# A change to a kernel

A Trainium2 kernel in raw Bass. Each change is traced through the code before it is run; then its result is given, and at the end why.

## The inputs

From the reference program:

~~~python
kernel_name = 'mk_conv_preact_d2_conv_nhwc16_8150a6'
_drawn_inputs = setup_inputs
def setup_inputs(seed: int = 0):
    np.random.seed(seed)
    _w = jnp.asarray
    def _rec_inputs():
        import jax
        import jax.numpy as jnp
        _gk = jax.random.key(seed)
        x = -7.109e-05 + 0.9999 * jax.random.normal(jax.random.fold_in(_gk, 1), (64, 256, 256, 16), jnp.float32)
        return x
    x = _rec_inputs()
    def _L0_conv_setup():
        import jax, jax.numpy as jnp
        import numpy as np
        from jax import lax
        N, H, W, C = (64, 256, 256, 16)
        O, K = (16, 3)
        key = jax.random.key(seed)
        k_in, k_u, k_v, k_w = jax.random.split(key, 4)
        u = jax.random.normal(k_u, (O, K), dtype=jnp.float32) * np.sqrt(2.0 / (O + K)).astype(np.float32)
        v = jax.random.normal(k_v, (O, K), dtype=jnp.float32) * np.sqrt(2.0 / (O + K)).astype(np.float32)
        w = jax.random.normal(k_w, (O, C), dtype=jnp.float32) * np.sqrt(2.0 / (O + C)).astype(np.float32)
        b = jnp.zeros((O,), dtype=jnp.float32)
        inputs = jax.random.normal(k_in, (N, H, W, C), dtype=jnp.float32)
        return {'inputs': inputs, 'u': u, 'v': v, 'w': w, 'b': b}
    _L0_conv_all = _L0_conv_setup()
    _L0_conv_in = {k: v for k, v in _L0_conv_all.items() if k in ('u', 'v', 'w', 'b', )}
    del _L0_conv_all
    def _L1_conv_setup():
        import jax, jax.numpy as jnp
        import numpy as np
        from jax import lax
        N, H, W, C = (64, 256, 256, 16)
        O, K = (16, 3)
        key = jax.random.key(seed)
        k_in, k_u, k_v, k_w = jax.random.split(key, 4)
        u = jax.random.normal(k_u, (O, K), dtype=jnp.float32) * np.sqrt(2.0 / (O + K)).astype(np.float32)
        v = jax.random.normal(k_v, (O, K), dtype=jnp.float32) * np.sqrt(2.0 / (O + K)).astype(np.float32)
        w = jax.random.normal(k_w, (O, C), dtype=jnp.float32) * np.sqrt(2.0 / (O + C)).astype(np.float32)
        b = jnp.zeros((O,), dtype=jnp.float32)
        inputs = jax.random.normal(k_in, (N, H, W, C), dtype=jnp.float32)
        return {'inputs': inputs, 'u': u, 'v': v, 'w': w, 'b': b}
    _L1_conv_all = _L1_conv_setup()
    _L1_conv_in = {k: v for k, v in _L1_conv_all.items() if k in ('u', 'v', 'w', 'b', )}
    del _L1_conv_all
    return {
        "x": x,
        "L0_conv_u": _L0_conv_in["u"],
        "L0_conv_v": _L0_conv_in["v"],
        "L0_conv_w": _L0_conv_in["w"],
        "L0_conv_b": _L0_conv_in["b"],
        "L1_conv_u": _L1_conv_in["u"],
        "L1_conv_v": _L1_conv_in["v"],
        "L1_conv_w": _L1_conv_in["w"],
        "L1_conv_b": _L1_conv_in["b"],
    }
def setup_inputs(seed=0):
    import zlib
    import numpy as np
    out = dict(_drawn_inputs(seed))
    spreads = {'L0_conv_b': (0.0, 0.1), 'L1_conv_b': (0.0, 0.1)}
    factors = {}
    for name, (base, spread) in spreads.items():
        noise = np.random.default_rng([zlib.crc32(name.encode()), seed]).standard_normal(out[name].shape)
        drawn = base * np.exp(spread * noise) if base else spread * noise
        out[name] = jnp.asarray(drawn.astype(out[name].dtype))
    for name, factor in factors.items():
        out[name] = (out[name] * factor).astype(out[name].dtype)
    return out
~~~

## The kernel

This version passes the check below.

~~~python
from contextlib import ExitStack
import numpy as np
import concourse.bass as bass
from concourse import mybir
IMAGES, H, W, C = 64, 256, 256, 16
P = 128
Q = 32
QUADS = 4
EPS = 1e-5
GN_GROUPS = 8
TAPS = 3
SIDES = 2
PAIRS = W // 2
SLOTS = PAIRS // QUADS
EACH = 8
ROUNDS = SLOTS // EACH
HQ = H // QUADS
HALVES = 2
HP = H + 2
HQP = HQ + 2
WIDE = EACH * HQ
ROW = W * C
BANK = 512
COUNT = H * W * 2
NTAP = SIDES * TAPS
FOLDS = 2 * ROUNDS - 1
FOLD = EACH // 2
PRM = Q * (1 + SIDES + TAPS) + 1
CST = Q * (SIDES + SIDES + 1) + 2
TURNS = HALVES * ROUNDS + 1
HALO0, HALO1 = 2 * (QUADS - 1), QUADS
ODDS_SUM, ODDS_PAD = 1, 2
EVENS_SUM = 2
HOOK_AFTER = 2
def freed(f):
    return slice(max(EACH * f - 1, 0), SLOTS if f == ROUNDS - 1 else EACH * (f + 1) - 1)
def freed_with(k):
    return next(f for f in range(ROUNDS) if k < freed(f).stop)
def round_of(y, p, f):
    before = ROUNDS * (2 * p - (p > 0)) if y == 0 else ROUNDS * (2 * p + 2 - (p == IMAGES - 1))
    return before + f
def small_products():
    order = [("sum", 0, 0)]
    for p in range(IMAGES + 1):
        if p < IMAGES:
            order.append(("bias", 0, p))
        if p:
            order.append(("bias", 1, p - 1))
        if p < IMAGES:
            order.append(("sum", 1, p))
        if p + 1 < IMAGES:
            order.append(("sum", 0, p + 1))
    return {key: n for n, key in enumerate(order)}
MINI = small_products()
def norms_before(y, p):
    return 2 * p + y
def squares_at(kind, p):
    if kind == "odds":
        return ROUNDS * (2 * p + 2) + (ROUNDS - 1 if p + 1 < IMAGES else 0)
    return ROUNDS * (2 * p + 1)
def build(nc, x, params, consts, out):
    fp32 = mybir.dt.float32
    ALU = mybir.AluOpType
    ACT = mybir.ActivationFunctionType
    AX = mybir.AxisListType
    x_rows = x.rearrange("n (g a) (q w) c -> n a g q (w c)", a=HALVES, q=QUADS)
    out_rows = out.rearrange("n (g a) (q w) c -> n a g q (w c)", a=HALVES, q=QUADS)
    with ExitStack() as ctx:
        def sb(name, shape):
            return ctx.enter_context(nc.sbuf_tensor(name, shape, fp32))
        def sem(name):
            return ctx.enter_context(nc.semaphore(name))
        raw = sb("raw", [P, HALVES, ROW])
        N0 = sb("evens", [P, PAIRS + 1, HQP])
        T1 = [sb(f"odds{i}", [P, SLOTS + 1, HP]) for i in range(2)]
        T2 = sb("result", [P, QUADS, EACH, HQ])
        pixels = sb("pixels", [P, HALVES, ROW])
        R = sb("relu", [P, QUADS, WIDE])
        fold = sb("fold", [P, QUADS, FOLD * HQ])
        junk = sb("junk", [P, QUADS, WIDE + HQ])
        par = [sb(f"parameters{y}", [P, PRM]) for y in range(2)]
        cst = sb("constants", [P, CST])
        w_plain = [sb("weights0", [P, (2 * NTAP + 2) * Q]), sb("weights1", [P, (NTAP + 1) * Q])]
        w0 = sb("scaled0", [P, (2 * NTAP + 2) * Q])
        w1 = [sb(f"scaled1{i}", [P, (NTAP + 1) * Q]) for i in range(2)]
        mixed = sb("mixed", [P, SIDES, Q])
        zeros = sb("zeros", [P, PAIRS + 1])
        acc = [sb(f"partial{y}", [P, ROUNDS]) for y in range(2)]
        acc_relu = sb("partial_relu", [P, ROUNDS])
        sums = [sb(f"sums{y}", [P, 2]) for y in range(2)]
        mom = [sb(f"moments{y}", [P, 2]) for y in range(2)]
        center = [mom[y][:, 0:1] for y in range(2)]
        small = [sb(f"small{y}", [P, 4]) for y in range(2)]
        scale = sb("scale", [P, 2])
        edge = sb("edge", [P, 1])
        bias = sb("bias", [P, 2])
        ps_y = ctx.enter_context(nc.psum_tensor("ps_y", [P, QUADS, BANK], fp32))
        ps_x = ctx.enter_context(nc.psum_tensor("ps_x", [P, QUADS, BANK], fp32))
        perm = cst[:, 0:SIDES * Q].rearrange("p (s m) -> p s m", s=SIDES)
        keep_side = cst[:, SIDES * Q:2 * SIDES * Q].rearrange("p (s m) -> p s m", s=SIDES)
        same_group = cst[:, 2 * SIDES * Q:(2 * SIDES + 1) * Q]
        keep = cst[:, CST - 2:CST - 1]
        drop = cst[:, CST - 1:CST]
        const_in = sem("const_in")
        zeros_set = sem("zeros_set")
        build_step = sem("build_step")
        image_in = [sem(f"image_in{a}") for a in range(HALVES)]
        image_out = [sem(f"image_out{a}") for a in range(HALVES)]
        turned_in = sem("turned_in")
        halo0 = sem("halo0")
        halo1 = sem("halo1")
        reduced0 = sem("reduced0")
        reduced1 = sem("reduced1")
        norm_step = sem("norm_step")
        rooted = sem("rooted")
        scaled0 = sem("scaled0")
        scaled1 = sem("scaled1")
        padded0 = sem("padded0")
        padded1 = sem("padded1")
        y_filled = sem("y_filled")
        x_filled = sem("x_filled")
        mini_filled = sem("mini_filled")
        mini_read = sem("mini_read")
        inverted = sem("inverted")
        added = sem("added")
        squared = sem("squared")
        relued = sem("relued")
        folded = sem("folded")
        turned_out = sem("turned_out")
        block = ctx.enter_context(nc.Block())
        @block.sync
        def _(sp):
            for y in range(2):
                sp.dma_start(par[y][:], params[y]).then_inc(const_in, 16)
            sp.dma_start(cst[:], consts).then_inc(const_in, 16)
            def load(p, f, a):
                if p >= IMAGES:
                    return
                if p:
                    sp.wait_ge(turned_in, TURNS * (p - 1) + (TURNS if f == ROUNDS - 1 else HALVES * (f + 1)))
                if ROUNDS * p + f:
                    sp.wait_ge(image_in[a], 16 * (ROUNDS * p + f))
                part = slice(Q * freed(f).start, Q * freed(f).stop)
                sp.dma_start(raw[:, a, :].rearrange("p (q y) -> p q y", q=QUADS)[:, :, part],
                             x_rows[p, a][:, :, part]).then_inc(image_in[a], 16)
            def store(p, f, a):
                if p < 0:
                    return
                sp.wait_ge(turned_out, HALVES * (ROUNDS * p + f) + a + 1)
                if ROUNDS * p + f:
                    sp.wait_ge(image_out[a], 16 * (ROUNDS * p + f))
                part = slice(Q * EACH * f, Q * EACH * (f + 1))
                sp.dma_start(out_rows[p, a][:, :, part],
                             pixels[:, a, :].rearrange("p (q y) -> p q y", q=QUADS)[:, :, part]
                             ).then_inc(image_out[a], 16)
            def pass_on(n, loaded, stored):
                if n:
                    sp.wait_ge(x_filled, n)
                load(*loaded)
                sp.wait_ge(y_filled, n + 1)
                store(*stored)
            for p in range(2):
                for f in range(ROUNDS):
                    for a in range(HALVES):
                        if p == 0 or f < ROUNDS - 1 or a == 0:
                            load(p, f, a)
            for p in range(IMAGES + 1):
                if p < IMAGES:
                    pass_on(round_of(0, p, 0), (p + 1, 3, 1), (p - 2, 1, 1))
                    pass_on(round_of(0, p, 1), (p + 2, 0, 0), (p - 2, 2, 0))
                    pass_on(round_of(0, p, 2), (p + 2, 0, 1), (p - 2, 2, 1))
                    pass_on(round_of(0, p, 3), (p + 2, 1, 0), (p - 2, 3, 0))
                else:
                    store(p - 2, 1, 1)
                    store(p - 2, 2, 0)
                    store(p - 2, 2, 1)
                    store(p - 2, 3, 0)
                if p:
                    pass_on(round_of(1, p - 1, 0), (p + 2, 1, 1), (p - 2, 3, 1))
                    pass_on(round_of(1, p - 1, 1), (p + 2, 2, 0), (p - 1, 0, 0))
                    pass_on(round_of(1, p - 1, 2), (p + 2, 2, 1), (p - 1, 0, 1))
                    pass_on(round_of(1, p - 1, 3), (p + 2, 3, 0), (p - 1, 1, 0))
                else:
                    load(p + 2, 1, 1)
                    load(p + 2, 2, 0)
                    load(p + 2, 2, 1)
                    load(p + 2, 3, 0)
            store(IMAGES - 1, 1, 1)
            for f in (2, 3):
                for a in range(HALVES):
                    store(IMAGES - 1, f, a)
            for a in range(HALVES):
                sp.wait_ge(image_out[a], 16 * ROUNDS * IMAGES)
        @block.gpsimd
        def _(pool):
            nc.gpsimd.memset(zeros[:], 0.0).then_inc(zeros_set, 1)
            def chunk(d):
                return N0[:, 1:1 + PAIRS, 1:1 + HQ].rearrange("p (q k) h -> p q k h", q=QUADS)[
                    :, :, FOLD * d:FOLD * (d + 1), :]
            def halo_of_evens(p):
                pool.wait_ge(turned_in, TURNS * (p + 1))
                pool.wait_ge(folded, FOLDS * (p + 1))
                for r in range(QUADS - 1):
                    above, below = slice(Q * r, Q * (r + 1)), slice(Q * (r + 1), Q * (r + 2))
                    if r:
                        pool.wait_ge(halo0, HALO0 * p + 2 * r)
                    nc.gpsimd.tensor_copy(N0[above, :, 1 + HQ], N0[below, :, 1]).then_inc(halo0, 1)
                    pool.wait_ge(halo0, HALO0 * p + 2 * r + 1)
                    nc.gpsimd.tensor_copy(N0[below, :, 0], N0[above, :, HQ]).then_inc(halo0, 1)
            def halo_of_odds(p):
                pool.wait_ge(added, round_of(0, p, 0) + 1)
                pool.wait_ge(halo0, HALO0 * (p + 1))
                t = T1[p % 2]
                for q in range(QUADS):
                    of = (q + 1) % QUADS
                    if q:
                        pool.wait_ge(halo1, HALO1 * p + q)
                    nc.gpsimd.tensor_copy(t[Q * q:Q * (q + 1), SLOTS, 1:1 + H],
                                          t[Q * of:Q * (of + 1), 0, 1:1 + H]).then_inc(halo1, 1)
            def folds(p):
                to = fold[:].rearrange("p q (k h) -> p q k h", h=HQ)
                for d in range(1, 2 * ROUNDS):
                    pool.wait_ge(turned_in, TURNS * p + HALVES * (freed_with(FOLD * d + FOLD - 1) + 1))
                    if d == 1:
                        if p:
                            pool.wait_ge(reduced0, p)
                            pool.wait_ge(halo1, HALO1 * p)
                    else:
                        pool.wait_ge(folded, FOLDS * p + d - 1)
                    nc.gpsimd.tensor_tensor(to, chunk(0) if d == 1 else to, chunk(d), ALU.add).then_inc(folded, 1)
            folds(0)
            halo_of_evens(0)
            for p in range(IMAGES):
                halo_of_odds(p)
                if p + 1 < IMAGES:
                    folds(p + 1)
                    halo_of_evens(p + 1)
        @block.tensor
        def _(pe):
            def group_sums(y, p):
                n = MINI["sum", y, p]
                pe.wait_ge(reduced1 if y else reduced0, p + 1)
                if n:
                    pe.wait_ge(mini_read, n)
                for q in range(QUADS):
                    for r in range(QUADS):
                        done = nc.tensor.matmul(ps_x[Q * q:Q * (q + 1), r, 0:2], same_group[Q * r:Q * (r + 1), :],
                                                sums[y][Q * r:Q * (r + 1), :], start=True, stop=True)
                done.then_inc(mini_filled, 1)
            def bias_product(y, p):
                n = MINI["bias", y, p]
                pe.wait_ge(scaled1 if y else scaled0, p + 1)
                pe.wait_ge(mini_read, n)
                weights = w1[p % 2] if y else w0
                for q in range(QUADS):
                    done = nc.tensor.matmul(ps_x[Q * q:Q * (q + 1), 0, 0:1],
                                            weights[0:Q, NTAP * Q:(NTAP + 1) * Q], center[y][0:Q, :],
                                            start=True, stop=True)
                done.then_inc(mini_filled, 1)
            def wrap_pair(t, side, i):
                at, part = NTAP + 2 + t, slice(0, Q)
                for r in range(QUADS):
                    rows = slice(Q * r, Q * (r + 1))
                    done = nc.tensor.matmul(ps_y[part, r, 0:HQ], w0[rows, at * Q:(at + 1) * Q],
                                            N0[rows, side, i:i + HQ],
                                            start=False, stop=False, skip_group_check=True)
                if t == 1:
                    for r in range(QUADS):
                        rows = slice(Q * r, Q * (r + 1))
                        done = nc.tensor.matmul(ps_y[part, r, 0:HQ], w0[rows, (NTAP + 1) * Q:(NTAP + 2) * Q],
                                                center[0][rows, :].to_broadcast([Q, HQ]),
                                                start=False, stop=False, skip_group_check=True)
                return done
            def conv0(p, f):
                n = round_of(0, p, f)
                if n:
                    pe.wait_ge(relued, n)
                if f == 0:
                    pe.wait_ge(scaled0, p + 1)
                    pe.wait_ge(padded0, p + 1)
                    pe.wait_ge(halo0, HALO0 * (p + 1))
                for t in range(NTAP):
                    side, i = t // TAPS, t % TAPS
                    for q in range(QUADS):
                        for r in range(QUADS):
                            k = SLOTS * q + EACH * f + side
                            rows, part = slice(Q * r, Q * (r + 1)), slice(Q * q, Q * (q + 1))
                            if f or q:
                                done = nc.tensor.matmul(ps_y[part, r, :], w0[rows, t * Q:(t + 1) * Q],
                                                        N0[rows, k:k + EACH, i:i + HQ],
                                                        start=(t == 0), stop=(t == NTAP - 1))
                            else:
                                nc.tensor.matmul(ps_y[part, r, HQ:WIDE], w0[rows, t * Q:(t + 1) * Q],
                                                 N0[rows, k + 1:k + EACH, i:i + HQ],
                                                 start=(t == 0), stop=False, skip_group_check=True)
                    if f == 0:
                        done = wrap_pair(t, side, i)
                    if t == HOOK_AFTER and f == 0:
                        if n:
                            pe.wait_ge(added, n)
                        bias_product(0, p)
                done.then_inc(y_filled, 1)
                if n:
                    pe.wait_ge(added, n)
                if f == 0:
                    pe.wait_ge(mini_read, MINI["bias", 0, p] + 1)
                for side in range(SIDES):
                    for q in range(QUADS):
                        for r in range(QUADS):
                            k = SLOTS * q + EACH * f + side
                            done = nc.tensor.matmul(ps_x[Q * q:Q * (q + 1), r, :], perm[Q * r:Q * (r + 1), side, :],
                                                    N0[Q * r:Q * (r + 1), k:k + EACH, 1:1 + HQ],
                                                    start=(side == 0), stop=(side == SIDES - 1))
                done.then_inc(x_filled, 1)
            def conv1(p, f):
                n = round_of(1, p, f)
                t1 = T1[p % 2]
                pe.wait_ge(relued, n)
                if f == 0:
                    pe.wait_ge(scaled1, p + 1)
                    pe.wait_ge(padded1, p + 1)
                    pe.wait_ge(added, round_of(0, p, ROUNDS - 1) + 1)
                    pe.wait_ge(halo1, HALO1 * (p + 1))
                last_mini = -1
                for t in range(NTAP):
                    side, i = t // TAPS, t % TAPS
                    for r in range(QUADS):
                        for q in range(QUADS):
                            k = EACH * f + side
                            done = nc.tensor.matmul(ps_y[Q * r:Q * (r + 1), q, :],
                                                    w1[p % 2][Q * q:Q * (q + 1), t * Q:(t + 1) * Q],
                                                    t1[Q * q:Q * (q + 1), k:k + EACH, HQ * r + i:HQ * (r + 1) + i],
                                                    start=(t == 0), stop=(t == NTAP - 1))
                    if t == HOOK_AFTER:
                        if f == 0:
                            pe.wait_ge(added, n)
                            bias_product(1, p)
                            last_mini = MINI["bias", 1, p]
                        if f == ODDS_SUM and p + 1 < IMAGES:
                            pe.wait_ge(added, n)
                            group_sums(1, p + 1)
                            last_mini = MINI["sum", 1, p + 1]
                        if f == EVENS_SUM and p + 2 < IMAGES:
                            pe.wait_ge(added, n)
                            group_sums(0, p + 2)
                            last_mini = MINI["sum", 0, p + 2]
                done.then_inc(y_filled, 1)
                pe.wait_ge(added, n)
                if last_mini >= 0:
                    pe.wait_ge(mini_read, last_mini + 1)
                for side in range(SIDES):
                    for r in range(QUADS):
                        for q in range(QUADS):
                            k = EACH * f + side
                            done = nc.tensor.matmul(ps_x[Q * r:Q * (r + 1), q, :], perm[Q * q:Q * (q + 1), side, :],
                                                    t1[Q * q:Q * (q + 1), k:k + EACH,
                                                       1 + HQ * r:1 + HQ * (r + 1)],
                                                    start=(side == 0), stop=(side == SIDES - 1))
                done.then_inc(x_filled, 1)
            pe.wait_ge(const_in, 16 * 3)
            group_sums(0, 0)
            for p in range(IMAGES + 1):
                if p < IMAGES:
                    for f in range(ROUNDS):
                        conv0(p, f)
                if p:
                    for f in range(ROUNDS):
                        conv1(p - 1, f)
                else:
                    pe.wait_ge(added, ROUNDS)
                    group_sums(1, 0)
                    group_sums(0, 1)
        @block.scalar
        def _(act):
            squares = [0]
            def root(y, p):
                act.wait_ge(inverted, norms_before(y, p) + 1)
                nc.scalar.activation(small[y][:, 1:2], small[y][:, 0:1], ACT.Sqrt).then_inc(rooted, 1)
            def square(source, into, to):
                if squares[0]:
                    act.wait_ge(squared, squares[0])
                nc.scalar.activation(into, source, ACT.Square, accum_out=to).then_inc(squared, 1)
                squares[0] += 1
            def stats_of_evens(p, f):
                act.wait_ge(turned_in, TURNS * p + HALVES * (f + 1))
                pairs = freed(f)
                chunk = N0[:, 1:1 + PAIRS, 1:1 + HQ].rearrange("p (q k) h -> p q k h", q=QUADS)[:, :, pairs, :]
                into = junk[:].rearrange("p q (k h) -> p q k h", h=HQ)[:, :, 0:pairs.stop - pairs.start, :]
                square(chunk, into, acc[0][:, f:f + 1])
            def stats_of_odds(p, f):
                act.wait_ge(added, round_of(0, p, f) + 1)
                square(T1[p % 2][:, EACH * f:EACH * (f + 1), 1:1 + H],
                       junk[:].rearrange("p q x -> p (q x)")[:, 0:EACH * H].rearrange("p (k h) -> p k h", h=H),
                       acc[1][:, f:f + 1])
            def relu(y, p, f):
                n = round_of(y, p, f)
                if f == 0:
                    act.wait_ge(mini_read, MINI["bias", y, p] + 1)
                act.wait_ge(y_filled, n + 1)
                if n:
                    act.wait_ge(added, n)
                if y == 0:
                    ins = nc.scalar.activation(R[:], ps_y[:], ACT.Relu, bias=bias[:, 0:1],
                                               accum_out=acc_relu[:, f:f + 1])
                else:
                    ins = nc.scalar.activation(R[:], ps_y[:], ACT.Relu, bias=bias[:, 1:2])
                ins.then_inc(relued, 1)
            def pad_evens(p):
                act.wait_ge(scaled0, p + 1)
                if p:
                    act.wait_ge(x_filled, round_of(0, p - 1, ROUNDS - 1) + 1)
                for part, row in ((slice(0, Q), 0), (slice(P - Q, P), HQP - 1)):
                    ins = nc.scalar.activation(N0[part, :, row], zeros[part, :], ACT.Identity,
                                               bias=center[0][part, :])
                ins.then_inc(padded0, 1)
            def pad_odds(p):
                act.wait_ge(scaled1, p + 1)
                act.wait_ge(halo1, HALO1 * (p + 1))
                t = T1[p % 2]
                nc.scalar.activation(t[:, :, 0:HP:H + 1],
                                     zeros[:, 0:2 * (SLOTS + 1)].rearrange("p (k a) -> p k a", a=2),
                                     ACT.Identity, bias=center[1])
                for part, k in ((slice(0, Q), 0), (slice(P - Q, P), SLOTS)):
                    ins = nc.scalar.activation(t[part, k, 1:1 + H], t[part, k, 1:1 + H], ACT.Identity,
                                               scale=keep[part, :], bias=edge[part, :])
                ins.then_inc(padded1, 1)
            act.wait_ge(const_in, 16 * 3)
            act.wait_ge(zeros_set, 1)
            for f in range(ROUNDS):
                stats_of_evens(0, f)
            root(0, 0)
            pad_evens(0)
            for p in range(IMAGES + 1):
                for f in range(ROUNDS):
                    if p == IMAGES:
                        break
                    relu(0, p, f)
                    if f and p + 1 < IMAGES:
                        stats_of_evens(p + 1, f - 1)
                    stats_of_odds(p, f)
                for f in range(ROUNDS):
                    if p:
                        relu(1, p - 1, f)
                    if f == 0 and p + 1 < IMAGES:
                        stats_of_evens(p + 1, ROUNDS - 1)
                    if f == ODDS_SUM and p < IMAGES:
                        root(1, p)
                    if f == EVENS_SUM and p + 1 < IMAGES:
                        root(0, p + 1)
                    if f == ODDS_PAD and p < IMAGES:
                        pad_odds(p)
                    if f == EVENS_SUM and p + 1 < IMAGES:
                        pad_evens(p + 1)
        @block.vector
        def _(dve):
            built = [0]
            def make(instruction):
                built[0] += 1
                instruction.then_inc(build_step, 1)
                dve.wait_ge(build_step, built[0])
            def weights(y):
                wt = par[y][:, 0:Q]
                u = par[y][:, Q:Q * (1 + SIDES)].rearrange("p (s m) -> p s m", s=SIDES)
                v = par[y][:, Q * (1 + SIDES):Q * (1 + SIDES + TAPS)].rearrange("p (i m) -> p i m", i=TAPS)
                taps = w_plain[y][:, 0:NTAP * Q].rearrange("p (t m) -> p t m", m=Q)
                whole = w_plain[y][:, NTAP * Q:(NTAP + 1) * Q]
                make(nc.vector.tensor_tensor(mixed[:], u, wt.unsqueeze(1).to_broadcast([P, SIDES, Q]), ALU.mult))
                for s in range(SIDES):
                    make(nc.vector.tensor_tensor(taps[:, s * TAPS:(s + 1) * TAPS, :], v,
                                                 mixed[:, s, :].unsqueeze(1).to_broadcast([P, TAPS, Q]), ALU.mult))
                make(nc.vector.tensor_reduce(whole, taps.rearrange("p t m -> p m t"), AX.X, ALU.add))
                if y == 0:
                    pad = w_plain[y][:, (NTAP + 1) * Q:(NTAP + 2) * Q]
                    ends = w_plain[y][:, (NTAP + 2) * Q:].rearrange("p (t m) -> p t m", m=Q)
                    for s in range(SIDES):
                        make(nc.vector.tensor_tensor(
                            ends[:, s * TAPS:(s + 1) * TAPS, :], taps[:, s * TAPS:(s + 1) * TAPS, :],
                            keep_side[:, s, :].unsqueeze(1).to_broadcast([P, TAPS, Q]), ALU.mult))
                    make(nc.vector.tensor_reduce(pad, ends.rearrange("p t m -> p m t"), AX.X, ALU.add))
                    make(nc.vector.tensor_tensor(pad, whole, pad, ALU.subtract))
            def turn_in(p, f):
                if p:
                    dve.wait_ge(x_filled, round_of(0, p - 1, f) + 1)
                turned = N0[:, :, 1:1 + HQ].rearrange("p k (g a) -> p a k g", a=HALVES)
                for a in range(HALVES):
                    dve.wait_ge(image_in[a], 16 * (ROUNDS * p + f + 1))
                    pixels_in = raw[:, a, :].rearrange("p (q k x) -> p q k x", q=QUADS, x=Q)
                    nc.vector.transpose(
                        turned[:, a, 1:1 + PAIRS, :].rearrange("p (q k) g -> p q k g", q=QUADS)[:, :, freed(f), :],
                        pixels_in[:, :, freed(f), :]).then_inc(turned_in, 1)
                if f == ROUNDS - 1:
                    nc.vector.transpose(turned[:, :, 0, :], raw[:, :, ROW - Q:ROW]).then_inc(turned_in, 1)
            def add(y, p, f):
                n = round_of(y, p, f)
                dve.wait_ge(relued, n + 1)
                dve.wait_ge(x_filled, n + 1)
                if y:
                    if ROUNDS * p + f:
                        dve.wait_ge(turned_out, HALVES * (ROUNDS * p + f))
                    nc.vector.tensor_tensor(T2[:].rearrange("p q k h -> p q (k h)"), ps_x[:], R[:],
                                            ALU.add).then_inc(added, 1)
                else:
                    nc.vector.tensor_tensor(
                        T1[p % 2][:, EACH * f:EACH * (f + 1), 1:1 + H].rearrange("p k (r h) -> p r k h", h=HQ),
                        ps_x[:].rearrange("p r (k h) -> p r k h", h=HQ), R[:].rearrange("p r (k h) -> p r k h", h=HQ),
                        ALU.add).then_inc(added, 1)
            def turn_out(p, f):
                dve.wait_ge(added, round_of(1, p, f) + 1)
                result = T2[:].rearrange("p q k (g a) -> p a (q k) g", a=HALVES)
                for a in range(HALVES):
                    if p:
                        dve.wait_ge(image_out[a], 16 * (ROUNDS * (p - 1) + f + 1))
                    to = pixels[:, a, :].rearrange("p (q k x) -> p q k x", q=QUADS, x=Q)
                    nc.vector.transpose(to[:, :, EACH * f:EACH * (f + 1), :],
                                        result[:, a, :, :].rearrange("p (q k) g -> p q k g", q=QUADS)
                                        ).then_inc(turned_out, 1)
            steps = [0]
            def step(instruction):
                steps[0] += 1
                instruction.then_inc(norm_step, 1)
                dve.wait_ge(norm_step, steps[0])
            def reduce_partials(y, p):
                if y == 0:
                    dve.wait_ge(folded, FOLDS * (p + 1))
                    dve.wait_ge(squared, squares_at("evens", p))
                    nc.vector.tensor_reduce(sums[0][:, 0:1], fold[:], AX.XY, ALU.add)
                    nc.vector.tensor_reduce(sums[0][:, 1:2], acc[0][:], AX.X, ALU.add).then_inc(reduced0, 1)
                    return
                dve.wait_ge(squared, squares_at("odds", p))
                step(nc.vector.tensor_reduce(sums[1][:, 0:1], acc_relu[:], AX.X, ALU.add))
                step(nc.vector.tensor_tensor(sums[1][:, 0:1], sums[1][:, 0:1], sums[0][:, 0:1], ALU.add))
                nc.vector.tensor_reduce(sums[1][:, 1:2], acc[1][:], AX.X, ALU.add).then_inc(reduced1, 1)
            def variance(y, p):
                n = MINI["sum", y, p]
                dve.wait_ge(mini_filled, n + 1)
                nc.vector.tensor_reduce(mom[y][:], ps_x[:, :, 0:2].rearrange("p r a -> p a r"), AX.X,
                                        ALU.add).then_inc(mini_read, 1)
                dve.wait_ge(mini_read, n + 1)
                step(nc.vector.tensor_tensor(small[y][:, 2:3], mom[y][:, 0:1], mom[y][:, 0:1], ALU.mult))
                step(nc.vector.tensor_scalar(small[y][:, 3:4], mom[y][:, 1:2], small[y][:, 2:3], EPS,
                                             ALU.subtract, ALU.add))
                nc.vector.reciprocal(small[y][:, 0:1], small[y][:, 3:4]).then_inc(inverted, 1)
            def scale_weights(y, p):
                dve.wait_ge(rooted, norms_before(y, p) + 1)
                one = scale[:, y:y + 1]
                step(nc.vector.tensor_scalar(small[y][:, 2:3], small[y][:, 1:2], small[y][:, 1:2],
                                             small[y][:, 3:4], ALU.mult, ALU.mult))
                step(nc.vector.tensor_scalar(small[y][:, 2:3], small[y][:, 2:3], -0.5, 1.5, ALU.mult, ALU.add))
                step(nc.vector.tensor_tensor(one, small[y][:, 2:3], small[y][:, 1:2], ALU.mult))
                if y:
                    nc.vector.tensor_tensor(edge[:], center[1], drop, ALU.mult)
                    nc.vector.tensor_scalar(w1[p % 2][:], w_plain[1][:], one, None, ALU.mult).then_inc(scaled1, 1)
                else:
                    nc.vector.tensor_scalar(w0[:], w_plain[0][:], one, None, ALU.mult).then_inc(scaled0, 1)
            def take_bias(y, p):
                dve.wait_ge(mini_filled, MINI["bias", y, p] + 1)
                nc.vector.tensor_tensor(bias[:, y:y + 1], par[y][:, PRM - 1:PRM], ps_x[:, 0, 0:1],
                                        ALU.subtract).then_inc(mini_read, 1)
            dve.wait_ge(const_in, 16 * 3)
            for y in range(2):
                weights(y)
            for f in range(ROUNDS):
                turn_in(0, f)
            reduce_partials(0, 0)
            variance(0, 0)
            scale_weights(0, 0)
            for p in range(IMAGES + 1):
                if p < IMAGES:
                    for f in range(ROUNDS):
                        if f == 0:
                            take_bias(0, p)
                        add(0, p, f)
                        if p + 1 < IMAGES:
                            turn_in(p + 1, f)
                for f in range(ROUNDS):
                    if p and f == 0:
                        take_bias(1, p - 1)
                    if p < IMAGES and f == ODDS_SUM:
                        variance(1, p)
                    if p + 1 < IMAGES and f == EVENS_SUM:
                        variance(0, p + 1)
                    if p:
                        add(1, p - 1, f)
                    if p < IMAGES and f == ODDS_SUM:
                        scale_weights(1, p)
                    if p + 1 < IMAGES and f == EVENS_SUM:
                        scale_weights(0, p + 1)
                    if p:
                        turn_out(p - 1, f)
                    if p < IMAGES and f == ODDS_SUM - 1:
                        reduce_partials(1, p)
                    if p + 1 < IMAGES and f == EVENS_SUM - 1:
                        reduce_partials(0, p + 1)
def constants():
    part, col = np.arange(P), np.arange(Q)
    a_in, c_in = part[:, None] % Q // C, part[:, None] % C
    a_out, c_out = col[None, :] // C, col[None, :] % C
    perm = np.stack([(c_in == c_out) & (a_in == 1 - s) & (a_out == s) for s in range(SIDES)], 1)
    keep_side = np.stack([np.broadcast_to(a_out == s, (P, Q)) for s in range(SIDES)], 1)
    per = C // GN_GROUPS
    group = (c_in // per == c_out // per) / COUNT
    quad, a = part // Q, part % Q // C
    drop = ((quad == 0) & (a == 0)) | ((quad == QUADS - 1) & (a == 1))
    return np.concatenate([perm.reshape(P, -1), keep_side.reshape(P, -1), group, ~drop[:, None], drop[:, None]],
                          axis=1).astype(np.float32)
def layer_params(u, v, w, b):
    part, col = np.arange(P), np.arange(Q)
    a_in, c_in = part[:, None] % Q // C, part[:, None] % C
    a_out, l = np.broadcast_to(col[None, :] // C, (P, Q)), np.broadcast_to(col[None, :] % C, (P, Q))
    sides = []
    for s in range(SIDES):
        j = a_in - a_out + 2 * s
        sides.append(np.where((j >= 0) & (j < TAPS), u[l, np.clip(j, 0, TAPS - 1)], 0))
    rows = [v[l, i] for i in range(TAPS)]
    return np.concatenate([w[l, c_in], *sides, *rows, b[part % C][:, None]], axis=1).astype(np.float32)
def kernel(x, L0_conv_u, L0_conv_v, L0_conv_w, L0_conv_b, L1_conv_u, L1_conv_v, L1_conv_w, L1_conv_b):
    import concourse.bacc as bacc
    from concourse.bass_utils import run_bass_kernel_spmd
    layers = [[np.asarray(a) for a in q] for q in (
        (L0_conv_u, L0_conv_v, L0_conv_w, L0_conv_b), (L1_conv_u, L1_conv_v, L1_conv_w, L1_conv_b))]
    arrays = {"x": np.ascontiguousarray(x),
              "params": np.ascontiguousarray(np.stack([layer_params(*q) for q in layers])),
              "consts": np.ascontiguousarray(constants())}
    nc = bacc.Bacc("TRN2", target_bir_lowering=False, num_devices=1, dynamic_dma_scratch_size=1024)
    aps = {n: nc.dram_tensor("in_" + n, a.shape, mybir.dt.from_np(a.dtype), kind="ExternalInput").ap()
           for n, a in arrays.items()}
    out = nc.dram_tensor("out", (IMAGES, H, W, C), mybir.dt.float32, kind="ExternalOutput").ap()
    build(nc, aps["x"], aps["params"], aps["consts"], out)
    result = run_bass_kernel_spmd(nc, [{"in_" + n: a for n, a in arrays.items()}], core_ids=[0])
    return result.results[0]["out"]
~~~

## The check

Each version is built for the chip and then run in the instruction-level simulator with its race detector on. The run must end, and the outputs must be finite and agree with the reference within bounds. A version can fail by a data race, a semaphore race, a deadlock, NaN or inf, wrong values, a read of memory that it has not written, or a refusal by the build. The simulator fills memory that was never written with NaN and refuses most reads of bytes that still belong to an earlier tile.

## Change 1, to the kernel above

~~~diff
--- before.py
+++ after.py
@@ -27,7 +27,7 @@
 FOLD = EACH // 2
 PRM = Q * (1 + SIDES + TAPS) + 1
 CST = Q * (SIDES + SIDES + 1) + 2
-TURNS = HALVES * ROUNDS + 1
+TURNS = HALVES * ROUNDS + 2
 HALO0, HALO1 = 2 * (QUADS - 1), QUADS
 ODDS_SUM, ODDS_PAD = 1, 2
 EVENS_SUM = 2
@@ -71,7 +71,7 @@
         def sem(name):
             return ctx.enter_context(nc.semaphore(name))
         raw = sb("raw", [P, HALVES, ROW])
-        N0 = sb("evens", [P, PAIRS + 1, HQP])
+        N0 = sb("evens", [P, PAIRS + 2, HQP])
         T1 = [sb(f"odds{i}", [P, SLOTS + 1, HP]) for i in range(2)]
         T2 = sb("result", [P, QUADS, EACH, HQ])
         pixels = sb("pixels", [P, HALVES, ROW])
@@ -80,11 +80,12 @@
         junk = sb("junk", [P, QUADS, WIDE + HQ])
         par = [sb(f"parameters{y}", [P, PRM]) for y in range(2)]
         cst = sb("constants", [P, CST])
-        w_plain = [sb("weights0", [P, (2 * NTAP + 2) * Q]), sb("weights1", [P, (NTAP + 1) * Q])]
-        w0 = sb("scaled0", [P, (2 * NTAP + 2) * Q])
+        w_plain = [sb("weights0", [P, (NTAP + TAPS + 2) * Q]), sb("weights1", [P, (NTAP + 1) * Q])]
+        w0 = sb("scaled0", [P, (NTAP + TAPS + 2) * Q])
         w1 = [sb(f"scaled1{i}", [P, (NTAP + 1) * Q]) for i in range(2)]
         mixed = sb("mixed", [P, SIDES, Q])
-        zeros = sb("zeros", [P, PAIRS + 1])
+        cut = sb("cut", [P, TAPS * Q])
+        zeros = sb("zeros", [P, PAIRS + 2])
         acc = [sb(f"partial{y}", [P, ROUNDS]) for y in range(2)]
         acc_relu = sb("partial_relu", [P, ROUNDS])
         sums = [sb(f"sums{y}", [P, 2]) for y in range(2)]
@@ -97,7 +98,7 @@
         ps_y = ctx.enter_context(nc.psum_tensor("ps_y", [P, QUADS, BANK], fp32))
         ps_x = ctx.enter_context(nc.psum_tensor("ps_x", [P, QUADS, BANK], fp32))
         perm = cst[:, 0:SIDES * Q].rearrange("p (s m) -> p s m", s=SIDES)
-        keep_side = cst[:, SIDES * Q:2 * SIDES * Q].rearrange("p (s m) -> p s m", s=SIDES)
+        drop_side = cst[:, SIDES * Q:2 * SIDES * Q].rearrange("p (s m) -> p s m", s=SIDES)
         same_group = cst[:, 2 * SIDES * Q:(2 * SIDES + 1) * Q]
         keep = cst[:, CST - 2:CST - 1]
         drop = cst[:, CST - 1:CST]
@@ -257,20 +258,13 @@
                                             weights[0:Q, NTAP * Q:(NTAP + 1) * Q], center[y][0:Q, :],
                                             start=True, stop=True)
                 done.then_inc(mini_filled, 1)
-            def wrap_pair(t, side, i):
-                at, part = NTAP + 2 + t, slice(0, Q)
+            def wrap_pair(t):
                 for r in range(QUADS):
                     rows = slice(Q * r, Q * (r + 1))
-                    done = nc.tensor.matmul(ps_y[part, r, 0:HQ], w0[rows, at * Q:(at + 1) * Q],
-                                            N0[rows, side, i:i + HQ],
-                                            start=False, stop=False, skip_group_check=True)
-                if t == 1:
-                    for r in range(QUADS):
-                        rows = slice(Q * r, Q * (r + 1))
-                        done = nc.tensor.matmul(ps_y[part, r, 0:HQ], w0[rows, (NTAP + 1) * Q:(NTAP + 2) * Q],
-                                                center[0][rows, :].to_broadcast([Q, HQ]),
-                                                start=False, stop=False, skip_group_check=True)
-                return done
+                    at = NTAP + 2 + t if t < TAPS else NTAP + 1
+                    source = N0[rows, PAIRS + 1, t:t + HQ] if t < TAPS else center[0][rows, :].to_broadcast([Q, HQ])
+                    nc.tensor.matmul(ps_y[0:Q, r, 0:HQ], w0[rows, at * Q:(at + 1) * Q], source,
+                                     start=False, stop=False, skip_group_check=True)
             def conv0(p, f):
                 n = round_of(0, p, f)
                 if n:
@@ -285,16 +279,11 @@
                         for r in range(QUADS):
                             k = SLOTS * q + EACH * f + side
                             rows, part = slice(Q * r, Q * (r + 1)), slice(Q * q, Q * (q + 1))
-                            if f or q:
-                                done = nc.tensor.matmul(ps_y[part, r, :], w0[rows, t * Q:(t + 1) * Q],
-                                                        N0[rows, k:k + EACH, i:i + HQ],
-                                                        start=(t == 0), stop=(t == NTAP - 1))
-                            else:
-                                nc.tensor.matmul(ps_y[part, r, HQ:WIDE], w0[rows, t * Q:(t + 1) * Q],
-                                                 N0[rows, k + 1:k + EACH, i:i + HQ],
-                                                 start=(t == 0), stop=False, skip_group_check=True)
-                    if f == 0:
-                        done = wrap_pair(t, side, i)
+                            done = nc.tensor.matmul(ps_y[part, r, :], w0[rows, t * Q:(t + 1) * Q],
+                                                    N0[rows, k:k + EACH, i:i + HQ], start=(t == 0),
+                                                    stop=(t == NTAP - 1), skip_group_check=True)
+                    if f == 0 and t < TAPS + 1:
+                        wrap_pair(t)
                     if t == HOOK_AFTER and f == 0:
                         if n:
                             pe.wait_ge(added, n)
@@ -472,12 +461,15 @@
                 if y == 0:
                     pad = w_plain[y][:, (NTAP + 1) * Q:(NTAP + 2) * Q]
                     ends = w_plain[y][:, (NTAP + 2) * Q:].rearrange("p (t m) -> p t m", m=Q)
-                    for s in range(SIDES):
-                        make(nc.vector.tensor_tensor(
-                            ends[:, s * TAPS:(s + 1) * TAPS, :], taps[:, s * TAPS:(s + 1) * TAPS, :],
-                            keep_side[:, s, :].unsqueeze(1).to_broadcast([P, TAPS, Q]), ALU.mult))
+                    far = cut[:].rearrange("p (t m) -> p t m", m=Q)
+                    make(nc.vector.tensor_tensor(
+                        ends, taps[:, 0:TAPS, :], drop_side[:, 0, :].unsqueeze(1).to_broadcast([P, TAPS, Q]), ALU.mult))
+                    make(nc.vector.tensor_tensor(
+                        far, taps[:, TAPS:NTAP, :], drop_side[:, 1, :].unsqueeze(1).to_broadcast([P, TAPS, Q]),
+                        ALU.mult))
+                    make(nc.vector.tensor_tensor(ends, ends, far, ALU.add))
                     make(nc.vector.tensor_reduce(pad, ends.rearrange("p t m -> p m t"), AX.X, ALU.add))
-                    make(nc.vector.tensor_tensor(pad, whole, pad, ALU.subtract))
+                    make(nc.vector.tensor_scalar(ends, ends, -1.0, None, ALU.mult))
             def turn_in(p, f):
                 if p:
                     dve.wait_ge(x_filled, round_of(0, p - 1, f) + 1)
@@ -490,6 +482,8 @@
                         pixels_in[:, :, freed(f), :]).then_inc(turned_in, 1)
                 if f == ROUNDS - 1:
                     nc.vector.transpose(turned[:, :, 0, :], raw[:, :, ROW - Q:ROW]).then_inc(turned_in, 1)
+                    ends = raw[:].rearrange("p a (w c) -> p a w c", c=C)[:, :, 0:W:W - 1, :]
+                    nc.vector.transpose(turned[:, :, PAIRS + 1, :], ends).then_inc(turned_in, 1)
             def add(y, p, f):
                 n = round_of(y, p, f)
                 dve.wait_ge(relued, n + 1)
@@ -575,8 +569,12 @@
                 for f in range(ROUNDS):
                     if p and f == 0:
                         take_bias(1, p - 1)
+                    if p < IMAGES and f == ODDS_SUM - 1:
+                        reduce_partials(1, p)
                     if p < IMAGES and f == ODDS_SUM:
                         variance(1, p)
+                    if p + 1 < IMAGES and f == EVENS_SUM - 1:
+                        reduce_partials(0, p + 1)
                     if p + 1 < IMAGES and f == EVENS_SUM:
                         variance(0, p + 1)
                     if p:
@@ -587,21 +585,17 @@
                         scale_weights(0, p + 1)
                     if p:
                         turn_out(p - 1, f)
-                    if p < IMAGES and f == ODDS_SUM - 1:
-                        reduce_partials(1, p)
-                    if p + 1 < IMAGES and f == EVENS_SUM - 1:
-                        reduce_partials(0, p + 1)
 def constants():
     part, col = np.arange(P), np.arange(Q)
     a_in, c_in = part[:, None] % Q // C, part[:, None] % C
     a_out, c_out = col[None, :] // C, col[None, :] % C
     perm = np.stack([(c_in == c_out) & (a_in == 1 - s) & (a_out == s) for s in range(SIDES)], 1)
-    keep_side = np.stack([np.broadcast_to(a_out == s, (P, Q)) for s in range(SIDES)], 1)
+    drop_side = np.stack([np.broadcast_to(a_out == 1 - s, (P, Q)) for s in range(SIDES)], 1)
     per = C // GN_GROUPS
     group = (c_in // per == c_out // per) / COUNT
     quad, a = part // Q, part % Q // C
     drop = ((quad == 0) & (a == 0)) | ((quad == QUADS - 1) & (a == 1))
-    return np.concatenate([perm.reshape(P, -1), keep_side.reshape(P, -1), group, ~drop[:, None], drop[:, None]],
+    return np.concatenate([perm.reshape(P, -1), drop_side.reshape(P, -1), group, ~drop[:, None], drop[:, None]],
                           axis=1).astype(np.float32)
 def layer_params(u, v, w, b):
     part, col = np.arange(P), np.arange(Q)
~~~

### Trace

1. Hunks in order.
 - `TURNS` goes from 9 to 10 counts of `turned_in` per image.
 - `N0` gets slot 129 (`PAIRS + 2` slots).
 - `w_plain[0]` and `w0` shrink from 14 to 11 blocks of Q. `cut` is new, and `zeros` grows to 130.
 - `keep_side` becomes `drop_side`.
 - `wrap_pair(t)` now issues four products per tap into bank r, partitions 0:32, columns 0:64.
 - The `conv0` main products become uniform and full width.
 - `weights(0)` builds `ends`, `far` and `pad` differently.
 - `turn_in` gets a second transpose at f == 3, reading `raw` at w = 0 and w = 255.
 - `reduce_partials` moves ahead of `variance`/`add` in the vector loop.
 - `constants()` emits `drop_side`.

2. Space. `N0` grows by 264 bytes per partition, `cut` by 384 and `zeros` by 4, while two weight buffers lose 384 each. The net is negative, so no space question arises.

3. Does every wait follow `TURNS` = 10? For f = 0..3 `turn_in` gives two increments each, then `turned[:, :, 0, :]`, then the new one: 8 + 1 + 1 = 10. Users are `load`, `halo_of_evens` (`TURNS * (p + 1)`), `folds` and `stats_of_evens` (`TURNS * p + HALVES * (f + 1)`). For p = 1, f = 3 the last is 10 + 8 = 18, reached after the pair transposes. The counts agree.

4. Weight arithmetic. Output slot 0 holds w = 255 (a_out 0) and w = 0 (a_out 1). For a_out 0 the tap of side 1 wrongly reads w = 0; for a_out 1 the tap of side 0 wrongly reads w = 255. `drop_side[s]` is `a_out == 1 - s`, so it selects side 0 for a_out 1 and side 1 for a_out 0. The a_in rows left nonzero are 1 (w = 255) and 0 (w = 0). The new transpose puts w = 0 in the first 16 partitions of each 32 and w = 255 in the next 16, which matches. `pad` is the positive sum of the dropped taps, taken before `ends` is multiplied by -1.0, and it multiplies `center`. Each `make` waits on `build_step`, so `far` is written before the add reads it. The block indices NTAP + 2 + t for t < 3 and NTAP + 1 fit in 11 blocks.

5. PSUM. At t = 0 all sixteen full-bank products start before `wrap_pair(0)`. Those set the bits of all 512 columns in quadrant 0 of each bank, and the wrap products with `start=False` then add. Later `start` is False, so nothing clears them. `wrap_pair(3)` ends well before t = 5, whose `done` carries the increment. As the Trainium skill's PSUM page states, matrix writes land in issue order. This part holds.

6. Slot 129 readiness. `conv0(p, 0)` waits for `halo0` and `padded0`. The pool's halo waits for `turned_in` at 10 * (p + 1), and copies over all slots, so rows 0 and 65 of slot 129 are filled between quadrants; `pad_evens` fills the two outer rows with `center[0]`, as the bias on the 130-wide `zeros`. Overwriting by `turn_in(p + 1, 3)` first waits for `x_filled` of `round_of(0, p, 3) + 1`, after all of image p's `conv0`.

7. Can the moved `reduce_partials` deadlock? With p = 1, f = 0 it waits for `squared` at 4 * 4 + 3 = 19. The scalar queue has 4 squares at start, 8 for image 0's loop and its trailing one, then 7 in image 1's first loop: 19, all issued before `relu(1, 0, 0)`. At f = 1, `reduce_partials(0, 2)` waits for 4 * 5 = 20, and that square follows `relu(1, 0, 0)`, which needs only `conv1(0, 0)` and earlier adds. `folded` comes from the pool after `halo_of_odds(1)` and `reduced0` >= 2, both past. `variance(1, 1)` precedes it, and its product sits in `conv1(0, 1)` after `added`, supplied by the f = 0 add. At the last trips the guards skip as before. `sums[0]` is read by the `step` chain of `reduce_partials(1, p)`, which waits for completion, before f = 1 rewrites it. No cycle is found.

8. The new read of `raw`. The lines are
 `ends = raw[:].rearrange("p a (w c) -> p a w c", c=C)[:, :, 0:W:W - 1, :]` and the transpose into `PAIRS + 1`. It covers `raw` elements 0:16 and 4080:4096 in both halves, at f == 3. Elements 4080:4096 lie in quarter 3, slot 31, inside `freed(3)` = 23..32. Elements 0:16 lie in quarter 0, slot 0, inside `freed(0)` = 0..7. Who may rewrite slot 0 before the read?

9. `load(p, 0, a)` waits for `turned_in` at `TURNS * (p - 1) + HALVES * (f + 1)`. For load(1, 0, 0) that is 10 * 0 + 2 = 2: both transposes of `turn_in(0, 0)`. Its other wait is `image_in[0]` >= 64, the end of load(0, 3, 0). Its destination part is `Q * 0 : Q * 7` = 0:224 of each quarter, so for quarter 0 it writes elements 0:16. This load is issued in the prologue, with no later wait.
 On the vector queue, `turn_in(0, 3)` waits for `image_in[a]` >= 64 and issues its two transposes, slot 0, then the new one, whose count is the tenth. Nothing makes the load wait for 10, and nothing makes the transpose precede the load. Both sides become free at about `image_in[0]` = 64, so the DMA write of `raw[:, 0, 0:16]` is unordered with the vector read of the same bytes. Before the change, slot 0's bytes were last read by `turn_in(p, 0)`, which is what the 2 stood for.

10. A middle trip. `load(p + 2, 0, 0)` is issued inside the `round_of(0, p, 1)` pass, waiting for 10 * (p + 1) + 2. `turn_in(p + 1, 3)` comes after `add(0, p, 3)`, two rounds later. Image p + 2's pixels can then replace w = 0 before the edge transpose reads them, so the correction column would also be wrong. The load of f = 3 does wait for the full 10, which protects w = 255 only.

11. Remaining operand question: the transpose takes `[P, 2, 2, 16]` into `[P, 2, 32]`, equal element counts, both fp32 in SBUF. Whether the builder insists on equal ranks is not shown, and the Trainium skill does not say.

12. Weighing. The unordered pair of step 9 exists on the first image on every schedule: a DMA write to `raw` slot 0 against the new vector read. It would be reported as a race before outputs are compared; wrong edge values from step 10 rank behind it. A refusal over the transpose's ranks is only possible. The forecast is a data race.

Verdict before the run: it fails with a data race (chance of passing: 4 in 100).

### Result

The version failed with a data race.

~~~text
RaceCondition: Single-core race (core 0)
READ(raw) without proper synchronization with prior op WRITE(raw) that updates image_in0 to 80, but this READ only waited on image_in0 >= 64. The prior op is SDMA packets on HWDGE queue of SP (qSPDynamicHW) engines 0,1,2,3,4,5,6,7,8,9,10,11,12,13,14,15 (#11 on engine 0).
Prior Instruction I-71 :  SP DMACopy wait:S[image_in0]>=64 out=[dt.float32@raw_set:[[8192, 128], [1024, 4], [1, 224]]] in=[dt.float32@in_x_set+1048576:[[8192, 128], [1024, 4], [1, 224]]] queue=qSPDynamicHW mode=Copy oob_is_err=True cce_op=AluOpType.bypass single_packet=False ant_dge_precooked=True  update:S[image_in0]+=16
Current Instruction I-82646 : DVE StreamTranspose out=[dt.float32@evens_set+8515:[[8580, 128], [1, 2], [2, 32]]] in=[dt.float32@raw_set:[[8192, 128], [4096, 2], [4080, 2], [1, 16]]]  update:S[turned_in]++1
~~~

## Trying a fix

Step 9 found this fault: the message's write is `load(1, 0, 0)`, raising `image_in0` to 80, and its read is the added edge transpose, waiting for 64. The load of f == 0 must wait for all `TURNS`; that keeps the combined edge transpose.

~~~diff
--- before.py
+++ after.py
@@ -139,5 +139,5 @@
                     return
                 if p:
-                    sp.wait_ge(turned_in, TURNS * (p - 1) + (TURNS if f == ROUNDS - 1 else HALVES * (f + 1)))
+                    sp.wait_ge(turned_in, TURNS * (p - 1) + (TURNS if f in (0, ROUNDS - 1) else HALVES * (f + 1)))
                 if ROUNDS * p + f:
                     sp.wait_ge(image_in[a], 16 * (ROUNDS * p + f))
~~~

Both halves of the f == 0 load now follow the tenth `turned_in` count, hence the edge read. The new risk is a deadlock: `load(p + 2, 0, 0)` holds the sync queue until `turn_in(p + 1, 3)`. That needs `load(p + 1, 3, 1)`, issued one pass earlier, and `add(0, p, 3)`, which needs no withheld store. No cycle appears. A fault hidden behind the first race remains possible, but the moved reductions and the weight arithmetic hold. Chance of passing: 88 in 100.

The patched version passed the check.

The pass confirms that the race is gone and that no deadlock or second fault stood behind it; the patched version was not run on a chip. The patch cures the fault by ordering both refills behind the last read. "must wait for all `TURNS`" is too strong: saving the w = 0 pixel before the refill would also serve. Given up is early refilling of `raw`: the f = 1 and f = 2 loads queue behind the held one.

## Why change 1 failed

The rule, from the code: the wait that frees a slot must count the last read of its bytes, or something ordered after that read. Before the change `turn_in(p, 0)` made that read of slot 0 in quarter 0, so `HALVES * (f + 1)` was enough.

A chip is exposed too: the Trainium skill's architecture page calls unsynchronised access by independent engines a real hazard, and image 1's pixels could reach image 0's edge correction (not run).

The trace in hindsight. Step 9 decided it, and the result bears it out. One clause of step 7 is too narrow: `relu(1, 0, 0)` does not need "only" `conv1(0, 0)` and earlier adds, since at f == 0 it also waits for the `mini_read` of `take_bias(1, 0)`. That call stands ahead of the moved `reduce_partials` on the vector queue, so the conclusion holds.

The result settles step 11's doubt: I-82646 was built with a four-level input pattern and a three-level output, so the ranks were accepted. Step 10's wrong edge values were not seen, since the race was reported first; in the patched version the reload of slot 0 waits for the edge transpose. Step 7's claim of no deadlock agrees with the patched version, where the moved `reduce_partials` stays. The weight arithmetic of step 4 and the accumulation of step 5 agree with its passing outputs.

To carry over. When a change adds a late read of a buffer that is refilled in pieces, find the piece holding each byte read and check that the refill's wait counts this read, or something ordered after it, not just the piece's former last reader.
